# A change to a kernel

A Trainium2 kernel in raw Bass. Each change is traced through the code before it is run; then its result is given, and at the end why.

## The inputs

From the reference program:

~~~python
kernel_name = 'mk_xattn_ffn_d1_seqx_r8_a8bc39'
~~~

The reference program's inputs, by name, type and shape:

~~~text
x: float32 [8, 128, 256]
ctx_2048: float32 [8, 128, 256]
L0_xattn_Wh: float32 [2, 128, 128]
L0_xattn_wg_w: float32 [256, 256]
L0_xattn_wo_w: float32 [256, 256]
L0_xattn_gn_gamma: float32 [256]
L0_xattn_gn_beta: float32 [256]
L0_ffn_gate_w: float32 [64, 256]
L0_ffn_w_gate_up: float32 [64, 352, 256]
L0_ffn_w_down: float32 [64, 256, 176]
L0_ffn_ws_gate_up: float32 [704, 256]
L0_ffn_ws_down: float32 [256, 352]
~~~

## The kernel

This version passes the check below. Parts that the changes do not touch are left out, as marked.

~~~python
import numpy as np
import concourse.bass as bass
from concourse import mybir
from contextlib import ExitStack
B, S, D = 8, 128, 256
N = B * S
H, HD = 2, 128
KD = D // 128
E, F, TOPK = 64, 176, 6
SF = 2 * F
FC = 88
LN_EPS, GN_EPS, TOP_EPS = 1e-5, 1e-3, 1e-20
MAXE = N // 128
BLK = MAXE + 1
COLS = (MAXE - 1) * E
EXTRA = (N * TOPK) // 128
TILES = E + EXTRA
ROW = 272
F1, F2 = 128, F - 128
UG = 64
GUW = 2 * F1 + UG + F2
WROW = KD * GUW + D
R = 16
U = R
GRP = 8
XR = 8
YR = 8
NACC = 4
MC = 4
MW = B * D // MC
LOOK_X, LOOK_R = XR - 1, 3
X_HELD = 2
SORTED = B - 2
ZROWS = 8
STEPS = B + 5
RETIRE = 60
LATE_ACC = (1, 2, 0)
KEPT = B // 2
P_BANK, V_BANK, SCORE = (2, 3, 6, 7), (4, 5, 0, 2), (3, 6)
X_BANK, W_BANK = (0, 1, 0, 1), (0, 3, 0, 3)
HALF = 4 * S
def program(nc, x, ctxT, Wh, wg, wo, gam, bet, gw, wa, wb, wsg, wsd, cst, out):
    f32, i32, u32 = mybir.dt.float32, mybir.dt.int32, mybir.dt.uint32
    ALU, ACT, AX = mybir.AluOpType, mybir.ActivationFunctionType, mybir.AxisListType
    xs = nc.dram_tensor("x_slots", [E * N, ROW], f32).ap()
    xm = xs[0:128 * E, :].rearrange("(r e) c -> r e c", e=E)
    acc = [out] + [nc.dram_tensor(f"acc_{j}", [N + 128, D], f32).ap() for j in range(1, NACC)]
    lst_d = nc.dram_tensor("tile_list", [128, 2], i32).ap()
    with ExitStack() as ctx:
        def sb(name, shape, dt=f32):
            return ctx.enter_context(nc.sbuf_tensor(name, shape, dt))
        def sem(name):
            return ctx.enter_context(nc.semaphore(name))
        X = sb("X", [128, B, D])
        CT = sb("CT", [128, H, N])
        XN = sb("XN", [128, B, D])
        XNT = sb("XNT", [128, KD, N])
        PT = sb("PT", [128, H, N])
        HX = sb("HX", [128, B, ROW])
        HN, HID, HE, HW = HX[:, :, 0:D], HX[:, :, D], HX[:, :, D + 1:D + 1 + TOPK], HX[:, :, D + 1 + TOPK:D + 1 + 2 * TOPK]
        VXG = sb("VXG", [128, XR * ROW])
        V = VXG[:, 0:H * B * HD].rearrange("p (h b e) -> p h b e", h=H, b=B)
        XG = VXG[:, :].rearrange("p (g c) -> p g c", g=XR)
        XO = HX
        HT = CT
        WR = XN[:, :, :].rearrange("p b d -> p (b d)").rearrange("p (k n) -> p k n", k=KD)
        KEEP = XNT[0:FC, :, :].rearrange("p k n -> p (k n)").rearrange("p (b c n) -> p b c n", b=B - KEPT, c=SF // FC)
        SH = sb("SH", [128, KEPT, D])
        YN = PT[:, :, :].rearrange("p h n -> p (h n)").rearrange("p (b d) -> p b d", b=B)
        WH3 = sb("WH3", [128, 3 * H * HD])
        WH, WHT, WW = (WH3[:, j * H * HD:(j + 1) * H * HD].rearrange("p (h e) -> p h e", h=H) for j in range(3))
        WGS = sb("WGS", [128, 2 * KD * D + KD * 2 * SF])
        WGT = WGS[:, 0:KD * D].rearrange("p (k d) -> p k d", k=KD)
        WOT = WGS[:, KD * D:2 * KD * D].rearrange("p (k d) -> p k d", k=KD)
        WSG = WGS[:, 2 * KD * D:].rearrange("p (k f) -> p k f", k=KD)
        GWT = sb("GWT", [128, KD, E])
        WSD = sb("WSD", [FC, SF // FC, D])
        GAM = sb("GAM", [128, KD])
        BET = sb("BET", [128, KD])
        CST = sb("CST", [128, 512])
        IDN, TRI, MASK = CST[:, 0:128], CST[:, 128:256], CST[:, 256:512]
        ONE = sb("ONE", [128, 128])
        IOE = sb("IOE", [128, BLK * E])
        THR = sb("THR", [128, COLS])
        RANKS = sb("RANKS", [128, BLK * E])
        SPARE = sb("SPARE", [128, 3])
        PM64 = sb("PM64", [128, 1])
        PMIN = sb("PMIN", [128, 1])
        ZERO = sb("ZERO", [128, 512])
        PID = sb("PID", [128, B], i32)
        SHARE = sb("SHARE", [128, 4, TOPK])
        WT = sb("WT", [128, 4])
        SLOT = sb("SLOT", [128, B, TOPK], i32)
        ATB = sb("ATB", [128, 3 * H * S])
        AT, AT0, AT1 = (ATB[:, j * H * S:(j + 1) * H * S].rearrange("p (h s) -> p h s", h=H) for j in range(3))
        VAL = ATB[:, 0:BLK * E]
        DMP = WH3[:, 0:BLK * E]
        NHALF = sb("NHALF", [128, 1])
# ... lines 99 to 101 left out
        STG = sb("STG", [128, B, 6])
        MVG = sb("MVG", [128, B, 2])
        VE1 = sb("VE1", [128, B])
        VEG = sb("VEG", [128, B])
        VE2 = sb("VE2", [128, 1])
        RSG = sb("RSG", [128, B])
        NBG = sb("NBG", [128, B])
# ... lines 109 to 111 left out
        ZG = sb("ZG", [128, 2, KD, 128])
        ZT = sb("ZT", [128, 2, KD, 128])
        NM = sb("NM", [128, 1])
        EX = sb("EX", [128, E])
        ZS = sb("ZS", [128, 1])
        TOP = sb("TOP", [128, 8])
        IDX = sb("IDX", [128, 8], u32)
        HP = sb("HP", [128, 8])
        HS = sb("HS", [128, 2, 8])
        TS = sb("TS", [128, 1])
        TD = sb("TD", [128, 1])
        RT = sb("RT", [128, 1])
        OH = sb("OH", [128, 2, TOPK, E])
        XI = OH[:, :, :, :].rearrange("p n j e -> p (n j e)")[:, 0:BLK * E]
        SEL = sb("SEL", [128, TOPK, E])
        RK = sb("RK", [128, TOPK])
        M = sb("M", [128, 2, E])
        MS = sb("MS", [128, B + 1, E])
        WARM = sb("WARM", [128, 1])
        SEX = sb("SEX", [128, SF])
        SSG = sb("SSG", [128, SF])
        SAC = sb("SAC", [128, SF])
        SACT = sb("SACT", [FC, SF // FC, 128])
        OVF = sb("OVF", [128, COLS])
        PRE = sb("PRE", [128, COLS])
        LE = sb("LE", [128, COLS])
        CNT = sb("CNT", [128, 1])
        LST = sb("LST", [128, 2], i32)
        XIR = sb("XIR", [128, U], i32)
        TT = sb("TT", [1, 2], i32)
        LROW = sb("LROW", [1, 256], i32)
        IDR = sb("IDR", [128, U], i32)
        YS = YN
        XT = sb("XT", [128, 2, KD, 128])
        SG = sb("SG", [128, 2, 2, 128])
        AC = sb("AC", [128, 2, 2, 128])
        WA = sb("WA", [128, R * WROW])
        WB = sb("WB", [128, R * D])
        SUM = [X[:, :, :].rearrange("p b d -> p (b d)"), CT[:, :, :].rearrange("p h n -> p (h n)"),
               XN[:, :, :].rearrange("p b d -> p (b d)"), WGS[:, 0:B * D]]
        ZROW = WA[:, (R - 3) * WROW:(R - 3) * WROW + ZROWS * ROW]
        RANK, ZB, WO, STB, LOGIT, GATE, UP, SDB = range(8)
        PS = ctx.enter_context(nc.psum_tensor("PS", [128, 8, 512], f32))
        ld = {n: sem("ld_" + n) for n in ("ctx0", "ctx1", "wh", "x0", "x1", "idn", "cst", "wg", "wo", "gb", "gw", "wsg", "wsd")}
        s_const, s_init = sem("s_const"), sem("s_init")
        s_wt, s_wtc, s_ww, s_wwc, s_p, s_pc, s_v, s_vc, s_xn, s_xt, s_xta, s_xtd = (
# ... lines 158 to 161 left out
        s_lg, s_nm, s_ex, s_m, s_rk, s_slot = (sem(n) for n in ("s_lg", "s_nm", "s_ex", "s_m", "s_rk", "s_slot"))
        s_sgu, s_sex, s_sact, s_st, s_stc, s_sd, s_shc = (
            sem(n) for n in ("s_sgu", "s_sex", "s_sact", "s_st", "s_stc", "s_sd", "s_shc"))
        s_v1, s_r1, s_vg, s_rg, s_nb, s_yn, s_v2, s_r2 = (
            sem(n) for n in ("s_v1", "s_r1", "s_vg", "s_rg", "s_nb", "s_yn", "s_v2", "s_r2"))
# ... lines 167 to 177 left out
        s_fin, s_turn, s_xturn, s_sp = sem("s_fin"), sem("s_turn"), sem("s_xturn"), sem("s_sp")
        s_sum0, s_sum1, s_sum2, s_sum3 = ([sem(f"s_sum{j}_{c}") for c in range(MC)] for j in range(NACC))
        s_sum = sem("s_sum")
        s_mark, s_tail = sem("s_mark"), sem("s_tail")
        block = ctx.enter_context(nc.Block())
        def late_tiles(eng, T, tile, t=E):
            with eng.If(T > t):
                tile(t // U, t % U)
                if t + 1 < TILES - 1:
                    late_tiles(eng, T, tile, t + 1)
        def sums_of(j):
            return acc[j][0:N, :].rearrange("(b p) d -> p b d", p=128)
        def piece(j, c):
            return SUM[j][:, c * MW:(c + 1) * MW]
        def piece_rows(j, c):
            return piece(j, c).rearrange("p (b d) -> p b d", d=D), sums_of(j)[:, c * B // MC:(c + 1) * B // MC, :]
        def home(t):
            return t % NACC if t < RETIRE else LATE_ACC[(t - RETIRE) % len(LATE_ACC)]
        def on_home(t):
            return t // NACC if t < RETIRE else RETIRE // NACC + (t - RETIRE) // len(LATE_ACC)
        def tile_landed(eng, i, n):
            if not isinstance(i, int):
                ge(eng, s_acc[n % NACC], i * (16 * U // NACC) + 16 * (n // NACC + 1))
            elif i * U + n >= 0:
                eng.wait_ge(s_acc[home(i * U + n)], 16 * (on_home(i * U + n) + 1))
        def scattered(eng, K, j):
            if j in LATE_ACC:
                late = (K + (E - RETIRE + len(LATE_ACC) - 1 - LATE_ACC.index(j))) * 43 // 128
                eng.wait_ge(s_acc[j], late * 16 + 16 * (RETIRE // NACC))
            else:
                eng.wait_ge(s_acc[j], 16 * (RETIRE // NACC))
        def sum_in(eng, j, c, landed):
            here, rows = piece_rows(j, c)
            eng.dma_start(here, rows).then_inc(landed[c], 16)
        def ge(eng, s, v):
            if not isinstance(v, int) or v > 0:
                eng.wait_ge(s, v)
        def rows_loaded(eng, i, w):
            if isinstance(i, int) and i * U + w >= E:
                eng.wait_ge(s_og[w % XR], i * (16 * U // XR) + (16 * (w // XR + 1) - 16 * E // XR))
            else:
                eng.wait_ge(s_g[w % XR], i * (16 * U // XR) + 16 * (w // XR + 1))
        def slot_rows(i, w):
            return (XO if isinstance(i, int) and i * U + w >= E else XG)[:, w % XR, :]
        def heads_of(b):
            return PS[:, 4 + b // 2, (b % 2) * D:(b % 2 + 1) * D]
        @block.sync
        def _(sp):
            def x_in(half):
                sp.dma_start(X[:, 4 * half:4 * half + 4, :], x[:, 4 * half:4 * half + 4, :]).then_inc(ld[f"x{half}"], 16)
            def ctx_in(half):
                cols = slice(half * HALF, (half + 1) * HALF)
                sp.dma_start(CT[:, :, cols], ctxT[:, :, cols]).then_inc(ld[f"ctx{half}"], 16)
            sp.dma_start(WH, Wh).then_inc(ld["wh"], 16)
            sp.dma_start(IDN, cst[:, 0:128]).then_inc(ld["idn"], 16)
            ctx_in(0)
            x_in(0)
# ... lines 235 to 242 left out
            sp.dma_start(WSG, wsg).then_inc(ld["wsg"], 16)
            sp.dma_start(WSD[:], wsd).then_inc(ld["wsd"], 16)
            sp.wait_ge(s_xinit, 1)
            sp.dma_start(xs[0:128 * E, :].rearrange("(p k r) c -> p k (r c)", p=128, r=ZROWS),
                         ZROW.unsqueeze(1).to_broadcast([128, E // ZROWS, ZROWS * ROW])).then_inc(s_xinit, 16)
            sp.wait_ge(s_const, 1)
            sp.dma_start(acc[0][N:N + 128, :], ZERO[:, 0:D]).then_inc(s_init, 16)
            def shared_out(s):
                sp.wait_ge(s_shc, s + 1)
                sp.dma_start(acc[1][s * S:(s + 1) * S, :], SH[:, s, :]).then_inc(s_ost, 16)
            def load(u, e):
                big, rest = ((wa[e], wb[e]) if isinstance(e, int) else
                             (wa[bass.ds(e, 1)].rearrange("o p n -> (o p) n"), wb[bass.ds(e, 1)].rearrange("o p n -> (o p) n")))
                sp.dma_start(WA[:, u * WROW:(u + 1) * WROW], big).then_inc(s_w[u % GRP], 16)
                sp.dma_start(WB[0:F2, u * D:(u + 1) * D], rest).then_inc(s_w[u % GRP], 16)
            def load_next(i, u, e):
                sp.wait_ge(s_d, i * U + (u - R + 1))
                sp.sem_inc(s_sp)
                sp.wait_ge(s_w[u % GRP], i * (32 * U // GRP) + 32 * (u // GRP))
                sp.sem_inc(s_sp)
                load(u, e)
            sp.wait_ge(s_wbz, 1)
            for t in range(R):
                if t == R - 3:
                    sp.wait_ge(s_xinit, 17)
                ge(sp, s_w[t % GRP], 32 * (t // GRP))
                load(t, t)
            for j in range(1, NACC):
                first = KEPT if j == 1 else 0
                sp.dma_start(acc[j][first * S:N + 128, :].rearrange("(p r) d -> p r d", p=128),
                             ZERO[:, 0:D].unsqueeze(1).to_broadcast([128, BLK - first, D])).then_inc(s_init, 16)
            for i in range(B + 2):
                if i < B:
                    sp.wait_ge(s_x2, i + 1)
                    sp.dma_start(out[i * S:(i + 1) * S, :], X[:, i, :]).then_inc(s_ost, 16)
                if 5 <= i < 5 + KEPT:
                    shared_out(i - 5)
            def x_first(t):
                if t < TOPK:
                    sp.wait_ge(s_pos[TOPK - 1 - t], 32)
                sp.dma_start(XG[:, t, :], xm[:, t, :]).then_inc(s_g[t], 16)
            sp.wait_ge(s_tsc, 16 * TOPK * SORTED)
            for t in range(4):
                x_first(t)
            sp.wait_ge(s_list, 1)
            sp.dma_start(lst_d, LST[:]).then_inc(s_lstd, 16)
            for t in range(4, XR):
                x_first(t)
            sp.wait_ge(s_lstd, 16)
            sp.dma_start(LROW[:], lst_d.rearrange("(o t) c -> o (t c)", o=1)).then_inc(s_lrow, 16)
            T = sp.value_load(TT[0:1, 0:1], min_val=E, max_val=TILES - 1)
            K = sp.value_load(TT[0:1, 1:2], min_val=0, max_val=TILES - 1 - E)
            sp.wait_ge(s_lrow, 16)
            with sp.Fori(1, E // U) as i:
                for u in range(U):
                    load_next(i, u, i * U + u)
            def load_late(i, u):
                e = sp.value_load(LROW[0:1, bass.ds(i * (2 * U) + (2 * u + 1), 1)], min_val=0, max_val=E - 1)
                load_next(i, u, e)
            load_late(E // U, 0)
            late_tiles(sp, T, lambda i, u: load_late(i + (u + 1) // U, (u + 1) % U))
            scattered(sp, K, 3)
            for c in range(MC):
                if c >= 2:
                    sp.wait_ge(s_sum3[c - 2], 16)
                sum_in(sp, 3, c, s_sum3)
            for j, landed in ((2, s_sum2), (0, s_sum0), (1, s_sum1)):
                scattered(sp, K, j)
                for c in range(MC):
                    sum_in(sp, j, c, landed)
            for c in range(MC):
                here, rows = piece_rows(0, c)
                sp.wait_ge(s_sum, c + 1)
                sp.dma_start(rows, here).then_inc(s_fin, 16)
            sp.wait_ge(s_fin, 16 * MC)
        @block.gpsimd
        def _(pool):
# ... lines 320 to 340 left out
            pool.wait_ge(s_init, 3)
            nc.gpsimd.tensor_scalar(PMIN[:], PM64[:], float(E), float(E), ALU.add, ALU.min).then_inc(s_const, 1)
            nc.gpsimd.memset(WB[:], 0.0).then_inc(s_wbz, 1)
            minus_half = NHALF[:, 0:1].to_broadcast([128, 4])
# ... lines 345 to 348 left out
            def group_scale(g):
                c = slice(2 * g, 2 * g + 2)
                pool.wait_ge(s_vg, g + 1)
                nc.gpsimd.tensor_tensor(RSG[:, c], VEG[:, c], minus_half[:, 0:2], ALU.pow).then_inc(s_rg, 1)
            group_scale(0)
            for i in range(B + 2):
# ... lines 355 to 357 left out
                for j in range(TOPK):
# ... lines 359 to 364 left out
                    if 0 <= k < SORTED:
                        if j == 0:
                            if k == 0:
                                pool.wait_ge(s_xinit, 17)
                            pool.wait_ge(s_slot, k + 1)
                        pool.indirect_dma_start(xs, bass.IndirectOffsetOnAxis(ap=SLOT[:, k, j:j + 1], axis=0),
                                                HX[:, k, :], None).then_inc(s_tsc, 16)
            def sorted_rows(k, p):
                pool.indirect_dma_start(xs, bass.IndirectOffsetOnAxis(ap=SLOT[:, k, p:p + 1], axis=0),
                                        HX[:, k, :], None).then_inc(s_pos[p], 16)
            pool.wait_ge(s_slot, B - 1)
# ... lines 376 to 383 left out
            def gather(i, w):
                t = i * U
                pool.wait_ge(s_xi, t + (w - E + 1))
                if t + w >= E + XR:
                    pool.wait_ge(s_act, t + (w - XR + 1))
                pool.sem_inc(s_turn)
                pool.indirect_dma_start(XO[:, w % XR, :].bitcast(i32), None, xs.bitcast(i32),
                                        bass.IndirectOffsetOnAxis(ap=XIR[:, w % U:w % U + 1], axis=0)).then_inc(s_og[w % XR], 16)
            def step(i, u):
                t = i * U
                if isinstance(i, int) and i == 0 and u == 0:
                    pool.wait_ge(s_init, 3 + NACC * 16)
                    pool.wait_ge(s_ost, 16 * (B + KEPT))
                if isinstance(i, int) and i == 0 and u == U - XR:
                    pool.wait_ge(s_tsc, 16 * TOPK * SORTED)
# ... lines 399 to 412 left out
                pool.indirect_dma_start(acc[j],
                                        bass.IndirectOffsetOnAxis(ap=IDR[:, u:u + 1], axis=0),
                                        YS[:, u % YR, :], None, compute_op=ALU.add).then_inc(s_acc[j], 16)
            for u in range(U):
                step(0, u)
# ... lines 418 to 423 left out
            T = pool.value_load(TT[0:1, 0:1], min_val=E, max_val=TILES - 1)
            def late_step(i, u):
                step(i, u)
                if i * U + u + XR < TILES + LOOK_R:
                    with pool.If(T > i * U + (u + XR - LOOK_R)):
                        gather(i, u + XR)
# ... lines 430 to 433 left out
        def _(act):
            def product(j):
                act.wait_ge(s_p, j + 1)
                nc.scalar.copy(PT[:, j % 2, (j // 2) * HALF:(j // 2 + 1) * HALF], PS[:, P_BANK[j], :]).then_inc(s_pc, 1)
            def value(g):
                act.wait_ge(s_v, g + 1)
                nc.scalar.copy(V[:, :, 2 * g:2 * g + 2, :],
                               PS[:, V_BANK[g], :].rearrange("p (h b e) -> p h b e", h=H, b=2)).then_inc(s_vc, 1)
            def relu_gate(g):
                act.wait_ge(s_wr, g + 1)
                nc.scalar.activation(WR[:, g % 2, (g // 2) * HALF:(g // 2 + 1) * HALF], PS[:, W_BANK[g], :],
                                     ACT.Relu).then_inc(s_wrc, 1)
            def normalise(b):
                act.wait_ge(s_nb, b // 2 + 1)
                nc.scalar.activation(YN[:, b, :], heads_of(b), ACT.Identity,
                                     bias=NBG[:, b:b + 1], scale=RSG[:, b:b + 1]).then_inc(s_yn, 1)
            def affine(b):
                act.wait_ge(s_zt, b + 1)
                ge(act, s_z, b - 1)
                for k in range(KD):
                    last = nc.scalar.activation(ZG[:, b % 2, k, :], PS[:, ZB, k * 128:(k + 1) * 128], ACT.Identity,
                                                bias=BET[:, k:k + 1], scale=GAM[:, k:k + 1])
                last.then_inc(s_zg, 1)
            def rows_in(t, w):
                ge(act, s_xr, t + (w + 1))
                ge(act, s_gu, t + (w - 1))
                nc.scalar.copy(XT[:, w % 2, :, :],
                               PS[:, w % 2, 0:256].rearrange("p (k n) -> p k n", k=KD)).then_inc(s_xt2, 1)
            def hidden_shared(s):
                act.wait_ge(s_st, s + 1)
                if s < KEPT:
                    ge(act, s_sd, s)
                nc.scalar.copy(SACT[:] if s < KEPT else KEEP[:, s - KEPT, :, :],
                               PS[0:FC, STB, :].rearrange("p (c n) -> p c n", c=SF // FC)).then_inc(s_stc, 1)
            act.wait_ge(s_wt, 1)
            nc.scalar.copy(WHT, PS[:, 0, 0:256].rearrange("p (h e) -> p h e", h=H)).then_inc(s_wtc, 1)
            act.wait_ge(s_ww, 1)
            nc.scalar.copy(WW, PS[:, 1, 0:256].rearrange("p (h e) -> p h e", h=H)).then_inc(s_wwc, 1)
            for j in range(2):
                product(j)
            value(0)
            value(1)
            for j in range(2, 4):
                product(j)
            for g in range(2):
                act.wait_ge(s_xt, g + 1)
                nc.scalar.copy(XNT[:, :, g * 256:(g + 1) * 256],
                               PS[:, X_BANK[g], :].rearrange("p (k n) -> p k n", k=KD)).then_inc(s_xta, 1)
            value(2)
            value(3)
            relu_gate(0)
            normalise(0)
# ... lines 486 to 489 left out
            for i in range(STEPS):
# ... lines 491 to 495 left out
                if 0 <= i - 4 < B - 1:
                    hidden_shared(i - 4)
                if 0 <= i - 5 < KEPT:
                    s = i - 5
                    act.wait_ge(s_sd, s + 1)
                    nc.scalar.copy(SH[:, s, :], PS[:, SDB, 0:D]).then_inc(s_shc, 1)
                if 0 <= i - 1 < B:
                    r = i - 1
# ... lines 504 to 509 left out
                if 0 <= i - 3 < B:
                    s = i - 3
                    act.wait_ge(s_sgu, s + 1)
                    ge(act, s_sact, s)
                    nc.scalar.activation(SEX[:], PS[:, GATE, 0:SF], ACT.Tanh, scale=0.5).then_inc(s_sex, 1)
                    if s == B - 1:
                        rows_in(0, 0)
# ... lines 517 to 527 left out
            def x_load(w, e):
                rows = xm[:, e, :] if isinstance(e, int) else xm[:, bass.ds(e, 1), :].rearrange("r o c -> r (o c)")
                act.dma_start(XG[:, w % XR, :], rows).then_inc(s_g[w % XR], 16)
            def silu(t, w):
                act.wait_ge(s_gate, t + (w + 1))
                ge(act, s_act, t + (w - 1))
                nc.scalar.activation(SG[:, w % 2, 0, :], PS[:, 2 + w % 2, 0:128], ACT.Silu)
                nc.scalar.activation(SG[0:F2, w % 2, 1, :], PS[0:F2, 2 + w % 2, 128:256], ACT.Silu).then_inc(s_sg, 1)
# ... lines 536 to 548 left out
            def x_next(i, w):
                t = i * U
                ge(act, s_act, t + (w - XR + 1))
                act.sem_inc(s_xturn)
                x_load(w, t + w)
            def late_step(i, u):
                silu(i * U, u + 1)
                finish_step(i, u)
            def finish_step(i, u):
                t = i * U
                rows_in(t, u + LOOK_R)
                act.wait_ge(s_d, t + (u + 1))
                tile_landed(act, i, u - YR)
                act.wait_ge(s_share, t + (u + 1))
                nc.scalar.activation(YS[:, u % YR, :], PS[:, 6 + u % 2, 0:D], ACT.Copy,
                                     scale=WT[:, u % 4:u % 4 + 1]).then_inc(s_y, 1)
# ... lines 565 to 575 left out
            T = act.value_load(TT[0:1, 0:1], min_val=E, max_val=TILES - 1)
            late_tiles(act, T, late_step)
        @block.vector
        def _(dve):
            count = [0]
            def tick(ins):
                count[0] += 1
                ins.then_inc(s_dve, 1)
                return count[0]
            def need(n):
                dve.wait_ge(s_dve, n)
            def link(ins):
                need(tick(ins))
            v = nc.vector
            def x_stats(half):
                c = slice(4 * half, 4 * half + 4)
                dve.wait_ge(ld[f"x{half}"], 16)
                for b in range(4 * half, 4 * half + 4):
                    n = tick(v.bn_stats(ST1[:, b, :], X[:, b, :]))
                need(n)
                for b in range(4 * half, 4 * half + 4):
                    n = tick(v.bn_aggr(MV1[:, b, :], ST1[:, b, :]))
                need(n)
                v.tensor_scalar(VE1[:, c], MV1[:, c, 1], LN_EPS, None, ALU.add).then_inc(s_v1, 1)
            v.memset(ZROW, 0.0).then_inc(s_xinit, 1)
            v.memset(AC[:], 0.0)
# ... lines 602 to 619 left out
            def group_stats(g):
                c = slice(2 * g, 2 * g + 2)
                dve.wait_ge(s_o, g + 1)
                for b in (2 * g, 2 * g + 1):
                    n = tick(v.bn_stats(STG[:, b, :], heads_of(b)))
                need(n)
                for b in (2 * g, 2 * g + 1):
                    n = tick(v.bn_aggr(MVG[:, b, :], STG[:, b, :]))
                need(n)
                v.tensor_scalar(VEG[:, c], MVG[:, c, 1], GN_EPS, None, ALU.add).then_inc(s_vg, 1)
            def group_bias(g):
                c = slice(2 * g, 2 * g + 2)
                dve.wait_ge(s_rg, g + 1)
                v.scalar_tensor_tensor(NBG[:, c], MVG[:, c, 0], -1.0, RSG[:, c], ALU.mult, ALU.mult).then_inc(s_nb, 1)
            def h_rows(b):
                dve.wait_ge(s_r2, b + 1)
                v.tensor_scalar(HN[:, b, :], X[:, b, :], MV2[:, 0:1], RS2[:, 0:1],
                                ALU.subtract, ALU.mult).then_inc(s_h, 1)
# ... lines 638 to 650 left out
            def list_tiles(upto):
                need(upto)
                link(v.tensor_scalar(LE[:], PRE[:], PM64[:, 0:1], 0.0, ALU.is_le, ALU.add, accum_out=CNT[:, 0:1]))
                link(v.tensor_tensor(CNT[:], CNT[:], PMIN[:], ALU.add))
                link(v.tensor_copy(LST[:, 0:1], CNT[:]))
                v.tensor_scalar(TT[:, 0:1], PRE[0:1, COLS - 1:COLS], float(E), None, ALU.add)
                v.tensor_copy(TT[:, 1:2], PRE[0:1, COLS - 1:COLS])
                v.tensor_scalar(LST[:, 1:2], LST[:, 0:1], E - 1, None, ALU.bitwise_and).then_inc(s_list, 1)
            def overflow_rows(part):
                if part == 0:
                    n = tick(v.scalar_tensor_tensor(XI.rearrange("p (k e) -> p k e", e=E),
                                                    RANKS[:].rearrange("p (k e) -> p k e", e=E), float(E),
                                                    IOE[:, 0:E].unsqueeze(1).to_broadcast([128, BLK, E]), ALU.mult, ALU.add))
                elif part == 1:
                    n = tick(v.scalar_tensor_tensor(XI, XI, SPARE[:, 2:3], VAL, ALU.subtract, ALU.mult))
                else:
                    n = tick(v.tensor_scalar(XI, XI, SPARE[:, 2:3], None, ALU.add))
                return n
# ... lines 669 to 672 left out
            for i in range(STEPS):
# ... lines 674 to 682 left out
                if k is not None:
# ... lines 684 to 688 left out
                    v.scalar_tensor_tensor(SLOT[:, k, :], RK[:], float(E),
                                           HE[:, k, :] if k < SORTED else HS[:, k % 2, 0:TOPK],
                                           ALU.mult, ALU.add).then_inc(s_slot, 1)
                if i < 3:
                    group_stats(1 + i)
# ... lines 694 to 696 left out
                if b is not None:
                    dve.wait_ge(s_wo, b + 1)
                    v.tensor_tensor(X[:, b, :], PS[:, WO, 0:D], X[:, b, :], ALU.add).then_inc(s_x2, 1)
                if r is not None:
                    dve.wait_ge(s_ex, r + 1)
                    top = tick(v.max(TOP[:], EX[:]))
                if b is not None:
                    dve.wait_ge(s_x2, b + 1)
                    st = tick(v.bn_stats(ST2[:], X[:, b, :]))
                if r is not None:
                    need(top)
                    idx = tick(v.max_index(IDX[:], TOP[:], EX[:]))
                    ts = tick(v.tensor_reduce(TS[:], TOP[:, 0:TOPK], AX.X, ALU.add))
                if b is not None:
                    need(st)
                    mv = tick(v.bn_aggr(MV2[:], ST2[:]))
                if r is not None:
                    need(idx)
                    idf = tick(v.tensor_copy(HE[:, r, :], IDX[:, 0:TOPK]))
                    if r >= SORTED:
                        idf = tick(v.tensor_copy(HP[:, 0:TOPK], IDX[:, 0:TOPK]))
                    need(ts)
                    td = tick(v.scalar_tensor_tensor(TD[:], ZS[:], TOP_EPS, TS[:], ALU.mult, ALU.add))
                if b is not None:
                    need(mv)
                    v.tensor_scalar(VE2[:], MV2[:, 1:2], LN_EPS, None, ALU.add).then_inc(s_v2, 1)
                if r is not None:
                    need(idf)
                    chosen = HE[:, r, :]
                    if r >= SORTED:
                        chosen = HS[:, r % 2, 0:TOPK]
                        link(v.max(HS[:, r % 2, :], HP[:]))
                    oh = tick(v.tensor_tensor(OH[:, r % 2, :, :], IOE[:, 0:E].unsqueeze(1).to_broadcast([128, TOPK, E]),
                                              chosen.unsqueeze(2).to_broadcast([128, TOPK, E]), ALU.is_equal))
                    need(td)
                    rt = tick(v.reciprocal(RT[:], TD[:]))
                    need(oh)
                    ge(dve, s_rk, r - 1)
                    m = tick(v.tensor_reduce(M[:, r % 2, :], OH[:, r % 2, :, :].rearrange("p j e -> p e j"), AX.X, ALU.add))
                    need(rt)
                    v.tensor_scalar(HW[:, r, :], TOP[:, 0:TOPK], RT[:, 0:1], None, ALU.mult)
                    need(m)
                    v.tensor_tensor(MS[:, r + 1, :], MS[:, r, :], M[:, r % 2, :], ALU.add).then_inc(s_m, 1)
                if i == 0:
                    group_bias(1)
                if b is not None and s is None:
                    h_rows(b)
                if s is not None:
                    dve.wait_ge(s_sex, s + 1)
                    ssg = tick(v.scalar_tensor_tensor(SSG[:], SEX[:], 1.0, PS[:, GATE, 0:SF], ALU.add, ALU.mult))
                    if b is not None:
                        h_rows(b)
                    need(ssg)
                    ge(dve, s_st, s)
                    v.scalar_tensor_tensor(SAC[:], SSG[:], 0.5, PS[:, UP, 0:SF], ALU.mult, ALU.mult).then_inc(s_sact, 1)
                if k == B - 1:
                    upto = mark_rows()
                if s == B - 1:
                    list_tiles(upto)
            def rows_to(t, w, col, src):
                c = slice(col, col + 1) if isinstance(col, int) else bass.ds(col, 1)
                v.scalar_tensor_tensor(IDR[:, w % U:w % U + 1], src[:, D:D + 1].bitcast(i32), VAL[:, c], DMP[:, c],
                                       ALU.mult, ALU.add).then_inc(s_id, 1)
                ge(dve, s_y, t + (w - 3))
                v.scalar_tensor_tensor(SHARE[:, w % 4, :], src[:, D + 1:D + 1 + TOPK], IOE[:, c],
                                       src[:, D + 1 + TOPK:D + 1 + 2 * TOPK], ALU.is_equal, ALU.mult,
                                       accum_out=WT[:, w % 4:w % 4 + 1]).then_inc(s_share, 1)
            def hidden(t, w):
                dve.wait_ge(s_sg, t + (w + 1))
                dve.wait_ge(s_gu, t + (w + 1))
                ge(dve, s_d, t + (w - 1))
                v.tensor_tensor(AC[:, w % 2, 0, :], SG[:, w % 2, 0, :], PS[:, 4 + w % 2, 0:128], ALU.mult)
                v.tensor_tensor(AC[0:F2, w % 2, 1, :], SG[0:F2, w % 2, 1, :], PS[UG:UG + F2, 2 + w % 2, 128:256],
                                ALU.mult).then_inc(s_act, 1)
            def overflow_index(i, w):
                col = dve.value_load(LROW[0:1, bass.ds(i * (2 * U) + 2 * w, 1)], min_val=0, max_val=BLK * E - 1)
                v.tensor_copy(XIR[:, w % U:w % U + 1], XI[:, bass.ds(col, 1)]).then_inc(s_xi, 1)
# ... lines 774 to 790 left out
            for u in range(U):
                step(0, u)
                if u in (2, 4, 6):
                    need(overflow_rows((u - 2) // 2))
                if u == U - XR - 1:
                    dve.wait_ge(s_lrow, 16)
                if u >= U - XR - 1 and u < U - 1:
                    overflow_index(0, E + u - (U - XR - 1))
            with dve.Fori(1, E // U - 1) as i:
                for u in range(U):
                    step(i, u)
            for u in range(U - 1):
                step(E // U - 1, u)
            dve.wait_ge(s_list, 1)
            T = dve.value_load(TT[0:1, 0:1], min_val=E, max_val=TILES - 1)
            step(E // U - 1, U - 1)
            late_tiles(dve, T, step)
            def total(j, k, c):
                return v.tensor_tensor(piece(j, c), piece(j, c), piece(k, c), ALU.add)
            for c in range(MC // 2, MC):
                dve.wait_ge(s_sum3[c], 16)
                dve.wait_ge(s_tail, (c + 1 - MC // 2) * B // MC)
                n = tick(v.tensor_tensor(piece(3, c), piece(3, c), PS[:, c - MC // 2, 0:MW], ALU.add))
            need(n)
            for c in range(MC):
                dve.wait_ge(s_sum3[c], 16)
                dve.wait_ge(s_sum2[c], 16)
                n = tick(total(2, 3, c))
            need(n)
            for c in range(MC):
                dve.wait_ge(s_sum0[c], 16)
                n = tick(total(0, 2, c))
            need(n)
            for c in range(MC):
                dve.wait_ge(s_sum1[c], 16)
                total(0, 1, c).then_inc(s_sum, 1)
        @block.tensor
        def _(pe):
            mm, tr = nc.tensor.matmul, nc.tensor.transpose
            def x_rows(g):
                pe.wait_ge(s_xn, 2 * g + 2)
                if g >= 2:
                    pe.wait_ge(s_xta, g - 1)
                for k in range(KD):
                    for b in range(2):
                        last = tr(PS[:, X_BANK[g], (k * 2 + b) * 128:(k * 2 + b + 1) * 128],
                                  XN[:, 2 * g + b, k * 128:(k + 1) * 128], IDN)
                last.then_inc(s_xt, 1)
            def warm(n):
                mm(PS[:, 7, 0:n], ZERO[:, 0:128], ZERO[:, 0:n], start=True, stop=True)
            def product(j):
                mm(PS[:, P_BANK[j], :], WW[:, j % 2, :], CT[:, j % 2, (j // 2) * HALF:(j // 2 + 1) * HALF],
                   start=True, stop=True).then_inc(s_p, 1)
            def value(g):
                for h in range(H):
                    for b in range(2):
                        last = mm(PS[:, V_BANK[g], (h * 2 + b) * 128:(h * 2 + b + 1) * 128],
                                  CT[:, h, (2 * g + b) * S:(2 * g + b + 1) * S], WH[:, h, :], start=True, stop=True)
                last.then_inc(s_v, 1)
            def scores(half):
                for h in range(H):
                    for b in range(4 * half, 4 * half + 4):
                        last = mm(PS[:, SCORE[h], 0:S], PT[:, h, b * S:(b + 1) * S],
                                  XNT[:, h, b * S:(b + 1) * S], start=(b == 0), stop=(b == B - 1))
                return last
            def gate(g):
                if g >= 2:
                    pe.wait_ge(s_wrc, g - 1)
                for k in range(KD):
                    last = mm(PS[:, W_BANK[g], :], WGT[:, k, (g % 2) * 128:(g % 2 + 1) * 128],
                              XNT[:, k, (g // 2) * HALF:(g // 2 + 1) * HALF], start=(k == 0), stop=(k == KD - 1))
                last.then_inc(s_wr, 1)
            def attend(g):
                for h in range(H):
                    last = mm(PS[:, 4 + g, :].rearrange("p (b h e) -> p b h e", b=2, h=H)[:, :, h, :], AT[:, h, :],
                              V[:, h, 2 * g:2 * g + 2, :], start=True, stop=True)
                last.then_inc(s_o, 1)
            def z_rows(b):
                pe.wait_ge(s_yn, b + 1)
                ge(pe, s_zg, b)
                for k in range(KD):
                    last = tr(PS[:, ZB, k * 128:(k + 1) * 128], YN[:, b, k * 128:(k + 1) * 128], IDN)
                last.then_inc(s_zt, 1)
            def rows(i, w):
                t = i * U
                rows_loaded(pe, i, w)
                ge(pe, s_xt2, t + (w - 1))
                for k in range(KD):
                    last = tr(PS[:, w % 2, k * 128:(k + 1) * 128], slot_rows(i, w)[:, k * 128:(k + 1) * 128], IDN)
                last.then_inc(s_xr, 1)
            def turn_shared(s):
                pe.wait_ge(s_sact, s + 1)
                ge(pe, s_stc, s)
                if s == 0:
                    pe.wait_ge(s_wrc, 4)
                for c in range(SF // FC):
                    last = tr(PS[0:FC, STB, c * 128:(c + 1) * 128], SAC[:, c * FC:(c + 1) * FC], IDN)
                last.then_inc(s_st, 1)
            pe.wait_ge(s_init, 2)
            warm(512)
            pe.wait_ge(ld["wh"], 16)
            pe.wait_ge(ld["idn"], 16)
            for h in range(H):
                last = tr(PS[:, 0, h * 128:(h + 1) * 128], WH[:, h, :], IDN)
            last.then_inc(s_wt, 1)
            warm(128)
            pe.wait_ge(s_wtc, 1)
            for h in range(H):
                last = mm(PS[:, 1, h * 128:(h + 1) * 128], WHT[:, h, :], WHT[:, h, :], start=True, stop=True)
            last.then_inc(s_ww, 1)
            pe.wait_ge(ld["ctx0"], 16)
            value(0)
            pe.wait_ge(s_wwc, 1)
            product(0)
            product(1)
# ... lines 906 to 931 left out
            for i in range(STEPS):
                if 0 <= i - 2 < B:
# ... lines 934 to 939 left out
                    ge(pe, s_slot, k)
                    mm(PS[:, RANK, 0:E], TRI, M[:, k % 2, :], start=True, stop=False)
                    mm(PS[:, RANK, 0:E], ONE[:], MS[:, k, :], start=False, stop=True).then_inc(s_rk, 1)
                    if k == B - 1:
                        mm(PS[:, LOGIT, 0:E], ONE[:], MS[:, B, :], start=True, stop=True).then_inc(s_cnt, 1)
                if 0 <= i - 1 < B:
                    r = i - 1
# ... lines 947 to 950 left out
                    for k in range(KD):
                        last = tr(PS[:, LOGIT, 256 + k * 128:256 + (k + 1) * 128], HN[:, r, k * 128:(k + 1) * 128], IDN)
                    last.then_inc(s_ht, 1)
                if 0 <= i - 4 < B - 1:
                    turn_shared(i - 4)
                if i < B:
                    pe.wait_ge(s_z, i + 1)
                    ge(pe, s_x2, i)
                    for k in range(KD):
                        last = mm(PS[:, WO, 0:D], ZT[:, i % 2, k, :], WOT[:, k, :], start=(k == 0), stop=(k == KD - 1))
                    last.then_inc(s_wo, 1)
                if 0 <= i - 1 < B:
# ... lines 963 to 966 left out
                    for k in range(KD):
                        last = mm(PS[:, LOGIT, 0:E], HT[:, k, r * S:(r + 1) * S], GWT[:, k, :],
                                  start=(k == 0), stop=(k == KD - 1))
                    last.then_inc(s_lg, 1)
# ... lines 971 to 977 left out
                if 0 <= i - 3 < B:
                    s = i - 3
                    if s == 0:
                        pe.wait_ge(ld["wsg"], 16)
                        pe.wait_ge(s_yn, 6)
                    ge(pe, s_sact, s)
                    for g in range(2):
                        for k in range(KD):
                            last = mm(PS[:, GATE + g, 0:SF], HT[:, k, s * S:(s + 1) * S], WSG[:, k, g * SF:(g + 1) * SF],
                                      start=(k == 0), stop=(k == KD - 1))
                    last.then_inc(s_sgu, 1)
                if 0 <= i - 4 < KEPT:
                    s = i - 4
                    if s == 0:
                        pe.wait_ge(ld["wsd"], 16)
                        pe.wait_ge(s_yn, B)
                    pe.wait_ge(s_stc, s + 1)
                    ge(pe, s_shc, s)
                    for c in range(SF // FC):
                        last = mm(PS[:, SDB, 0:D], SACT[:, c, :], WSD[:, c, :], start=(c == 0), stop=(c == SF // FC - 1))
                    last.then_inc(s_sd, 1)
            def gate_up(i, w):
                t = i * U
                pe.wait_ge(s_w[w % GRP], i * (32 * U // GRP) + 32 * (w // GRP + 1))
                pe.wait_ge(s_xt2, t + (w + 1))
                ge(pe, s_act, t + (w - 1))
                for c, (at, n) in enumerate(((0, F1), (F1, UG + F2), (F1 + UG + F2, F1))):
                    for k in range(KD):
                        base = w % R * WROW + k * GUW + at
                        last = mm(PS[0:n, (4 if c == 2 else 2) + w % 2, c % 2 * 128:(c % 2 + 1) * 128], WA[:, base:base + n], XT[:, w % 2, k, :],
                                  start=(k == 0), stop=(k == KD - 1))
                    if c == 1:
                        last.then_inc(s_gate, 1)
                last.then_inc(s_gu, 1)
            def step(i, u):
                t = i * U
                gate_up(i, u + 1)
                rows(i, u + LOOK_R)
                pe.wait_ge(s_act, t + (u + 1))
                ge(pe, s_y, t + (u - 1))
                mm(PS[:, 6 + u % 2, 0:D], AC[:, u % 2, 0, :], WA[:, u * WROW + KD * GUW:(u + 1) * WROW], start=True, stop=False)
                mm(PS[:, 6 + u % 2, 0:D], AC[:, u % 2, 1, :], WB[:, u * D:(u + 1) * D],
                   start=False, stop=True).then_inc(s_d, 1)
            rows(0, 0)
            rows(0, 1)
            pe.wait_ge(s_mark, 1)
            gate_up(0, 0)
            rows(0, 2)
            turn_shared(B - 1)
            pe.wait_ge(s_stc, B)
            for u in range(U):
                step(0, u)
            pe.wait_ge(s_list, 1)
            T = pe.value_load(TT[0:1, 0:1], min_val=E, max_val=TILES - 1)
            with pe.Fori(1, E // U - 1) as i:
                for u in range(U):
                    step(i, u)
            for u in range(U):
                step(E // U - 1, u)
            late_tiles(pe, T, step)
            pe.wait_ge(s_xt2, T + LOOK_R)
            for m in range(B - KEPT):
                for c in range(SF // FC):
                    last = mm(PS[:, m // 2, (m % 2) * D:(m % 2 + 1) * D], KEEP[:, m, c, :], WSD[:, c, :],
                              start=(c == 0), stop=(c == SF // FC - 1))
                last.then_inc(s_tail, 1)
def shape_constants():
    f = np.float32
    gam = (1.0 - 2.0 ** (-5.0 - np.arange(H, dtype=f))).astype(f)
    idx = np.arange(S, dtype=f)
    expo = idx[None, :] - idx[:, None]
    d = np.where(expo[None] <= 0, gam[:, None, None] ** expo[None], f(0)).astype(f)
    d = (d / np.sqrt(d.sum(axis=-1, dtype=f))[:, None, :]).astype(f)
    mask_t = d.transpose(2, 0, 1).reshape(S, H * S)
    tri = np.triu(np.ones((128, 128), f), 1)
    return np.ascontiguousarray(np.concatenate([np.eye(128, dtype=f), tri, mask_t], axis=1), dtype=f)
def kernel(**inputs):
    import concourse.bacc as bacc
    from concourse.bass_utils import run_bass_kernel_spmd
    a = {k: np.asarray(v) for k, v in inputs.items()}
    chunk = lambda w, p: w.reshape(-1, p, w.shape[-1]).transpose(1, 0, 2)
    gu = a["L0_ffn_w_gate_up"].reshape(E, SF, KD, 128).transpose(0, 3, 2, 1)
    arrays = {
        "x": a["x"].transpose(1, 0, 2),
        "ctxT": a["ctx_2048"].reshape(N, H, HD).transpose(2, 1, 0),
        "Wh": a["L0_xattn_Wh"].transpose(1, 0, 2),
        "wg": chunk(a["L0_xattn_wg_w"], 128),
        "wo": chunk(a["L0_xattn_wo_w"], 128),
        "gam": a["L0_xattn_gn_gamma"].reshape(KD, 128).T,
        "bet": a["L0_xattn_gn_beta"].reshape(KD, 128).T,
        "gw": chunk(a["L0_ffn_gate_w"].T, 128),
        "wa": np.concatenate([
            np.concatenate([gu[..., 0:F1], gu[..., F1:F], np.zeros_like(gu[..., 0:UG - F2]), gu[..., F + F1:SF],
                            gu[..., F:F + F1]], axis=3).reshape(E, 128, KD * GUW),
            a["L0_ffn_w_down"].transpose(0, 2, 1)[:, 0:F1, :]], axis=2),
        "wb": a["L0_ffn_w_down"].transpose(0, 2, 1)[:, F1:F, :],
        "wsg": chunk(a["L0_ffn_ws_gate_up"].T, 128),
        "wsd": chunk(a["L0_ffn_ws_down"].T, FC),
        "cst": shape_constants(),
    }
    arrays = {k: np.ascontiguousarray(v) for k, v in arrays.items()}
    nc = bacc.Bacc("TRN2", target_bir_lowering=False, num_devices=1)
    f32 = mybir.dt.float32
    args = [nc.dram_tensor("in_" + k, v.shape, f32, kind="ExternalInput").ap() for k, v in arrays.items()]
    out = nc.dram_tensor("out_rows", (N + 128, D), f32, kind="ExternalOutput").ap()
    program(nc, *args, out)
    r = run_bass_kernel_spmd(nc, [{"in_" + k: v for k, v in arrays.items()}], core_ids=[0])
    return np.asarray(r.results[0]["out_rows"])[:N].reshape(B, S, D)
~~~

## The check

Each version is built for the chip and then run in the instruction-level simulator with its race detector on. The run must end, and the outputs must be finite and agree with the reference within bounds. A version can fail by a data race, a semaphore race, a deadlock, NaN or inf, wrong values, a read of memory that it has not written, or a refusal by the build. The simulator fills memory that was never written with NaN and refuses most reads of bytes that still belong to an earlier tile.

## Change 1, to the kernel above

~~~diff
--- before.py
+++ after.py
@@ -8,7 +8,8 @@
 KD = D // 128
 E, F, TOPK = 64, 176, 6
 SF = 2 * F
-FC = 88
+SC = (128, 128, SF - 256)
+SW = 128 * len(SC)
 LN_EPS, GN_EPS, TOP_EPS = 1e-5, 1e-3, 1e-20
 MAXE = N // 128
 BLK = MAXE + 1
@@ -35,7 +36,7 @@
 STEPS = B + 5
 RETIRE = 60
 LATE_ACC = (1, 2, 0)
-KEPT = B // 2
+KEPT = B - 2
 P_BANK, V_BANK, SCORE = (2, 3, 6, 7), (4, 5, 0, 2), (3, 6)
 X_BANK, W_BANK = (0, 1, 0, 1), (0, 3, 0, 3)
 HALF = 4 * S
@@ -64,7 +65,7 @@
         XO = HX
         HT = CT
         WR = XN[:, :, :].rearrange("p b d -> p (b d)").rearrange("p (k n) -> p k n", k=KD)
-        KEEP = XNT[0:FC, :, :].rearrange("p k n -> p (k n)").rearrange("p (b c n) -> p b c n", b=B - KEPT, c=SF // FC)
+        KEEP = XNT[:, :, :].rearrange("p k n -> p (k n)")[:, 0:(B - KEPT) * SW].rearrange("p (b c n) -> p b c n", b=B - KEPT, c=len(SC))
         SH = sb("SH", [128, KEPT, D])
         YN = PT[:, :, :].rearrange("p h n -> p (h n)").rearrange("p (b d) -> p b d", b=B)
         WH3 = sb("WH3", [128, 3 * H * HD])
@@ -74,7 +75,7 @@
         WOT = WGS[:, KD * D:2 * KD * D].rearrange("p (k d) -> p k d", k=KD)
         WSG = WGS[:, 2 * KD * D:].rearrange("p (k f) -> p k f", k=KD)
         GWT = sb("GWT", [128, KD, E])
-        WSD = sb("WSD", [FC, SF // FC, D])
+        WSD = sb("WSD", [128, len(SC), D])
         GAM = sb("GAM", [128, KD])
         BET = sb("BET", [128, KD])
         CST = sb("CST", [128, 512])
@@ -131,7 +132,7 @@
         SEX = sb("SEX", [128, SF])
         SSG = sb("SSG", [128, SF])
         SAC = sb("SAC", [128, SF])
-        SACT = sb("SACT", [FC, SF // FC, 128])
+        SACT = sb("SACT", [128, len(SC), 128])
         OVF = sb("OVF", [128, COLS])
         PRE = sb("PRE", [128, COLS])
         LE = sb("LE", [128, COLS])
@@ -271,11 +272,11 @@
                 first = KEPT if j == 1 else 0
                 sp.dma_start(acc[j][first * S:N + 128, :].rearrange("(p r) d -> p r d", p=128),
                              ZERO[:, 0:D].unsqueeze(1).to_broadcast([128, BLK - first, D])).then_inc(s_init, 16)
-            for i in range(B + 2):
+            for i in range(4 + KEPT):
                 if i < B:
                     sp.wait_ge(s_x2, i + 1)
                     sp.dma_start(out[i * S:(i + 1) * S, :], X[:, i, :]).then_inc(s_ost, 16)
-                if 5 <= i < 5 + KEPT:
+                if i >= 5:
                     shared_out(i - 5)
             def x_first(t):
                 if t < TOPK:
@@ -284,6 +285,7 @@
             sp.wait_ge(s_tsc, 16 * TOPK * SORTED)
             for t in range(4):
                 x_first(t)
+            shared_out(KEPT - 1)
             sp.wait_ge(s_list, 1)
             sp.dma_start(lst_d, LST[:]).then_inc(s_lstd, 16)
             for t in range(4, XR):
@@ -464,7 +466,7 @@
                 if s < KEPT:
                     ge(act, s_sd, s)
                 nc.scalar.copy(SACT[:] if s < KEPT else KEEP[:, s - KEPT, :, :],
-                               PS[0:FC, STB, :].rearrange("p (c n) -> p c n", c=SF // FC)).then_inc(s_stc, 1)
+                               PS[:, STB, 0:SW].rearrange("p (c n) -> p c n", c=len(SC))).then_inc(s_stc, 1)
             act.wait_ge(s_wt, 1)
             nc.scalar.copy(WHT, PS[:, 0, 0:256].rearrange("p (h e) -> p h e", h=H)).then_inc(s_wtc, 1)
             act.wait_ge(s_ww, 1)
@@ -807,16 +809,13 @@
             late_tiles(dve, T, step)
             def total(j, k, c):
                 return v.tensor_tensor(piece(j, c), piece(j, c), piece(k, c), ALU.add)
-            for c in range(MC // 2, MC):
-                dve.wait_ge(s_sum3[c], 16)
-                dve.wait_ge(s_tail, (c + 1 - MC // 2) * B // MC)
-                n = tick(v.tensor_tensor(piece(3, c), piece(3, c), PS[:, c - MC // 2, 0:MW], ALU.add))
-            need(n)
             for c in range(MC):
                 dve.wait_ge(s_sum3[c], 16)
                 dve.wait_ge(s_sum2[c], 16)
                 n = tick(total(2, 3, c))
             need(n)
+            dve.wait_ge(s_tail, B - KEPT)
+            need(tick(v.tensor_tensor(piece(2, MC - 1), piece(2, MC - 1), PS[:, 0, 0:MW], ALU.add)))
             for c in range(MC):
                 dve.wait_ge(s_sum0[c], 16)
                 n = tick(total(0, 2, c))
@@ -883,8 +882,8 @@
                 ge(pe, s_stc, s)
                 if s == 0:
                     pe.wait_ge(s_wrc, 4)
-                for c in range(SF // FC):
-                    last = tr(PS[0:FC, STB, c * 128:(c + 1) * 128], SAC[:, c * FC:(c + 1) * FC], IDN)
+                for c, n in enumerate(SC):
+                    last = tr(PS[0:n, STB, c * 128:(c + 1) * 128], SAC[:, c * 128:c * 128 + n], IDN)
                 last.then_inc(s_st, 1)
             pe.wait_ge(s_init, 2)
             warm(512)
@@ -993,8 +992,8 @@
                         pe.wait_ge(s_yn, B)
                     pe.wait_ge(s_stc, s + 1)
                     ge(pe, s_shc, s)
-                    for c in range(SF // FC):
-                        last = mm(PS[:, SDB, 0:D], SACT[:, c, :], WSD[:, c, :], start=(c == 0), stop=(c == SF // FC - 1))
+                    for c, n in enumerate(SC):
+                        last = mm(PS[:, SDB, 0:D], SACT[0:n, c, :], WSD[0:n, c, :], start=(c == 0), stop=(c == len(SC) - 1))
                     last.then_inc(s_sd, 1)
             def gate_up(i, w):
                 t = i * U
@@ -1037,9 +1036,9 @@
             late_tiles(pe, T, step)
             pe.wait_ge(s_xt2, T + LOOK_R)
             for m in range(B - KEPT):
-                for c in range(SF // FC):
-                    last = mm(PS[:, m // 2, (m % 2) * D:(m % 2 + 1) * D], KEEP[:, m, c, :], WSD[:, c, :],
-                              start=(c == 0), stop=(c == SF // FC - 1))
+                for c, n in enumerate(SC):
+                    last = mm(PS[:, 0, m * D:(m + 1) * D], KEEP[0:n, m, c, :], WSD[0:n, c, :],
+                              start=(c == 0), stop=(c == len(SC) - 1))
                 last.then_inc(s_tail, 1)
 def shape_constants():
     f = np.float32
@@ -1072,7 +1071,7 @@
             a["L0_ffn_w_down"].transpose(0, 2, 1)[:, 0:F1, :]], axis=2),
         "wb": a["L0_ffn_w_down"].transpose(0, 2, 1)[:, F1:F, :],
         "wsg": chunk(a["L0_ffn_ws_gate_up"].T, 128),
-        "wsd": chunk(a["L0_ffn_ws_down"].T, FC),
+        "wsd": chunk(np.concatenate([a["L0_ffn_ws_down"].T, np.zeros((SW - SF, D), np.float32)], axis=0), 128),
         "cst": shape_constants(),
     }
     arrays = {k: np.ascontiguousarray(v) for k, v in arrays.items()}
~~~

### Trace

1. The diff, hunk by hunk.
- Constants: `FC` goes; `SC = (128, 128, SF - 256)` = (128, 128, 96) and `SW` = 384 come in, with SF = 352.
- `KEPT` goes from 4 to 6.
- `KEEP` becomes a 128-partition view of the first 768 columns of XNT.
- `WSD` becomes [128, 3, 256], `SACT` becomes [128, 3, 128], and `SH` grows with KEPT.
- SP: the loop bound is `4 + KEPT`, and the last `shared_out` moves after four `x_first` calls (s_shc, s_ost).
- ACT: `hidden_shared` reads `PS[:, STB, 0:SW]`, bank 3.
- DVE: the tail add moves from piece 3 to piece 2 and reads only bank 0 (s_tail).
- PE: transposes, down matmuls and tail matmuls are cut by SC.
- Host: wsd is padded to 384 rows and chunked by 128.

2. Names. Every printed use of `FC` (KEEP, WSD, SACT, hidden_shared, turn_shared, two matmul loops, the wsd array) is replaced. Left-out lines cannot be checked for it; no printed line points to another use.

3. Space. SH gains 2 x 1024 = 2048 B, WSD loses 1024 B and SACT loses 512 B, a net 512 B per partition. The printed buffers come to roughly 206,000 B against about 212,992 usable, so some 7 KB remains even before the small growth. It fits.

4. Host layout. `L0_ffn_ws_down.T` is [352, 256]; with 32 zero rows it is [384, 256]. Chunking by 128 gives [128, 3, 256], the shape of `WSD[:]`. Row c*128 + p sits at WSD[p, c]. The transposes take `SAC[:, c * 128:c * 128 + n]`, giving columns 0:128, 128:256, 256:352, so hidden unit c*128 + p also lands on partition p of chunk c. Contraction indices agree.

5. Is bank 3 read where nothing was written? The third transpose writes `PS[0:96, 3, 256:384]`, while the copy reads partitions 96 to 127 of those columns too. An earlier writer exists: `gate(g)` with W_BANK[1] = W_BANK[3] = 3 writes `PS[:, 3, :]`, all 128 partitions and 512 columns, and `turn_shared(0)` waits `s_wrc` 4 before its first transpose. The values there are finite gate products. The full-height transposes may clear written bits over the bank, but the Trainium skill's PSUM page says that only bits are cleared and unwritten bytes keep old data readable by ScalarE. So the copy gets stale, finite numbers.

6. Do these stale numbers reach a result? They land in SACT[96:128, 2, :] or KEEP[96:128, m, 2, :]. The down matmuls use `SACT[0:n, c, :]` with `WSD[0:n, c, :]`, n = 96 for c = 2; the tail uses `KEEP[0:n, m, c, :]`. Partitions 96 to 127 are never an operand for chunk 2.

7. Are those extra PSUM bytes ordered? Before: ACT itself waited `s_wr` for gate(3) in `relu_gate`. After: PE's next write to bank 3 outside the transposes is gate_up(0, 1), issued after `pe.wait_ge(s_stc, B)`. Between iterations `ge(pe, s_stc, s)` holds the transposes. Ordered on both sides.

8. KEEP over XNT. The first KEEP write is s = 6, after `s_st` 7, which follows PE's `s_wrc` 4, hence the end of gate's XNT reads. Index s - KEPT is 0 for 6 and 1 for 7, within b = 2. Flat size 2 x 384 = 768 of 2048. SUM uses X, CT, XN and WGS, not XNT, so KEEP survives until the tail.

9. The longer SDB chain on PE and ACT. First trip i = 4, s = 0: PE waits `s_stc` 1, matmul, s_sd = 1; ACT copies SH[0] at i = 5. Middle, i = 8, s = 4: PE's turn_shared(4) raises s_st to 5; ACT's hidden_shared(4) waits s_st 5 and s_sd 4 (PE at i = 7), giving s_stc 5; ACT then waits s_sd 4 for SH[3], giving s_shc 4; PE waits s_stc 5 and s_shc 4, then raises s_sd to 5. Last, i = 9, s = 5: s_stc 6 and s_shc 5 come from ACT's i = 9, needing only s_st 6 and s_sd 5. ACT's SH[5] copy at i = 10 needs s_sd 6. hidden_shared(6) has no s_sd wait, and it writes KEEP, so none is needed. No cycle.

10. Bank 7 afterwards. Can step(0, 1) overwrite PS bank 7 while ACT still copies SH[5]? PE waits `s_stc` 8 first. hidden_shared(7), whose call is left out, needs s_sact 8, hence s_sex 8, which ACT raises at i = 10 after the SH[5] copy is issued. The PSUM page gives ScalarE as strict FIFO, so the copy is done when that later instruction signals. Closed.

11. SP order. The loop runs i = 0..9: out rows 0..7, shared_out(0..4) at i = 5..9. Then `s_tsc`, x_first(0..3) waiting s_pos[5..2], then shared_out(5) waiting s_shc 6, then s_list. s_shc 6 needs nothing that SP issues later. Pool's `s_ost` target is 16 * (8 + 6) = 224, and SP issues 8 + 6 DMAs of 16. Pool's s_ost wait sits in step(0, 0), after the printed definition and left-out calls of sorted_rows, so x_first's s_pos waits precede it. s_list comes later than before for SP only; no engine raising s_shc waits on lst_d.

12. acc[1] initial rows. `first` = 6: rows 768 to 1151 are 384 = 128 x 3, and BLK - first = 3, so the zero source [128, 3, 256] matches. Rows 0 to 767 come from shared_out(0..5). The ranges are disjoint and complete. s_init still totals 3 + 64, awaited by pool before scattering along with s_ost.

13. Tail on PE. After `s_xt2` >= T + 3, ACT has finished reading banks 0 and 1. m = 0 fills PS[:, 0, 0:256], m = 1 fills 256:512. m = 1's start clears the bits of the bank, but m = 0's group is complete, and data stay. s_tail reaches 2.

14. Tail on DVE. total(2, 3, c) waits s_sum3[c] and s_sum2[c]; `need(n)` completes all four. Then `s_tail` 2, and piece(2, 3) += PS[:, 0, 0:512]. MW = 512, so piece 3 covers columns 1536:2048, batches 6 and 7, exactly s = 6 and 7. One PSUM input, SBUF output, legal. `need(tick(...))` holds total(0, 2, 3) until the add has landed. The removed loop's s_sum3 waits for c = 2, 3 are still met in the total loop, and no other consumer counted on the old s_tail value 4.

15. Matmul legality. Stationary [96, 128] and moving [96, 256] both start at partition 0; output 256 fp32 within bank 7 or 0. Transpose outputs start at partition 0. Bank 3's last column used is 383. All legal.

16. Weighing. No fault is found on the printed lines. The riskiest new access is ACT's read of `PS[:, STB, 0:SW]` on partitions 96 to 127, closed by gate's full write of bank 3 and by the `[0:n]` slices in the matmuls. The remaining doubt is how strictly a checker treats cleared bits there, and the left-out lines. The forecast is a pass.

Verdict before the run: it passes the check (chance of passing: 86 in 100).

### Result

The version passed the check. It also gave the right result on a Trainium2 chip.

## Why change 1 passed

A near version deadlocked:

~~~text
DeadlockException: Deadlock detected!
simulate(): machine quiescent with 5 timeline(s) still parked — deadlock:
  The program has branches, so an instruction said to be still to come may never run.
  Core 0: PL is stuck at I-2039 (EventSemaphore, just before kernel.py:414): s_ost (Sem166) is 208 and must be >= 224. Everything found on this core that adds to it has run; SP I-140 (DMACopy, kernel.py:253) is the last in program order.
[cut]
~~~

From that version to this one:

~~~diff
--- before.py
+++ after.py
@@ -273,9 +273,9 @@
                 sp.dma_start(acc[j][first * S:N + 128, :].rearrange("(p r) d -> p r d", p=128),
                              ZERO[:, 0:D].unsqueeze(1).to_broadcast([128, BLK - first, D])).then_inc(s_init, 16)
-            for i in range(B + 2):
+            for i in range(4 + KEPT):
                 if i < B:
                     sp.wait_ge(s_x2, i + 1)
                     sp.dma_start(out[i * S:(i + 1) * S, :], X[:, i, :]).then_inc(s_ost, 16)
-                if 5 <= i < 5 + KEPT:
+                if i >= 5:
                     shared_out(i - 5)
             def x_first(t):
@@ -286,4 +286,5 @@
             for t in range(4):
                 x_first(t)
+            shared_out(KEPT - 1)
             sp.wait_ge(s_list, 1)
             sp.dma_start(lst_d, LST[:]).then_inc(s_lstd, 16)
~~~

The easiest place to break is the count on `s_ost`. Pool starts its work on tile 0 only after `pool.wait_ge(s_ost, 16 * (B + KEPT))`. KEPT goes from 4 to 6, so the target rises from 192 to 224: eight blocks of `out` and six shared blocks of `acc[1]`, 16 each.

SP's loop runs `4 + KEPT` = 10 trips. It sends eight `out` blocks and, at i = 5 to 9, `shared_out(0)` to `shared_out(4)`: 13 DMAs, 208. The sixth comes from the added `shared_out(KEPT - 1)` after `x_first(0)` to `x_first(3)`, which makes 14 DMAs, 224.

The near version lacks that line. Its message says that `s_ost` "is 208 and must be >= 224", with everything found that adds to it already run. The missing 16 is that one DMA. The rule comes from the code and the message: a `wait_ge` is met only if the issued increments sum to at least its target.

The new line closes no cycle on the printed code. It waits for `s_shc` 6, which ACT raises after copying SH[5] at i = 10, and that needs `s_sd` 6 from PE; neither step needs a later SP instruction.

The wider read of bank 3 also holds: `gate` wrote the whole bank, and the matmuls take only `[0:n]`.

The trace in hindsight. The forecast was right. Step 11 decided it: SP sends 8 + 6 DMAs against a target of 224, the count that the near version misses by 16. The pass settles for the simulator the doubt left in step 16 about reading partitions 96 to 127 of bank 3, and the chip run gave the right result too. Step 10 rested on the left-out call of `hidden_shared(7)`, and step 11 on the left-out calls of `sorted_rows`; step 2 could not see the left-out lines for `FC`.

To carry over. When a change raises a constant that sets a wait's target, as KEPT does in `16 * (B + KEPT)`, recount the DMAs that every loop on the issuing queue really sends, and check that any one moved out of the loop is still issued and waits on nothing behind it.
